# Placement of the weight-piece transposes among the context groups on the tensor engine in the first trip

A Trainium2 kernel in raw Bass, reviewed for correctness before it was run.

## The reference

~~~python
import numpy as np
import jax
import jax.numpy as jnp
def _softmax(x, axis=-1):
    return jax.nn.softmax(x, axis=axis)
def _gelu(x):
    return jax.nn.gelu(x, approximate=True)
def _silu(x):
    return jax.nn.silu(x)
def _sigmoid(x):
    return jax.nn.sigmoid(x)
def _layernorm(x, axis=-1, eps=1e-05):
    m = jnp.mean(x, axis=axis, keepdims=True)
    v = jnp.var(x, axis=axis, keepdims=True)
    return (x - m) / jnp.sqrt(v + eps)
def _scatter_add(tgt, idx, src, axis=0):
    return tgt.at[idx].add(src)
def _segment_sum(src, seg, n):
    return jax.ops.segment_sum(src, seg, n)
kernel_name = 'mk_perceiver_d1_seqx_r2_9a9e29'
def setup_inputs(seed: int=0):
    np.random.seed(seed)
    _w = jnp.asarray
    def _rec_inputs():
        import jax
        import jax.numpy as jnp
        _rk = jax.random.key(seed)
        x = -0.0003929 + 0.9999 * jax.random.normal(jax.random.fold_in(_rk, 1), (16, 64, 512), jnp.float32)
        _lenS = 64 - jax.random.randint(jax.random.fold_in(_rk, 7), (16,), 0, max(1, 64 // 4) + 1, jnp.int32)
        _lenS2 = 1601 - jax.random.randint(jax.random.fold_in(_rk, 8), (16,), 0, max(1, 1601 // 4) + 1, jnp.int32)
        _ctx_1024P = jax.random.normal(jax.random.fold_in(_rk, 11), (16, 16, 512), jnp.float32)
        _ctx_1024c = jax.random.dirichlet(jax.random.fold_in(_rk, 511), 0.3 * jnp.ones((16,), jnp.float32), (16, 1601))
        _ctx_1024t = jnp.einsum('bsk,bkd->bsd', _ctx_1024c, _ctx_1024P)
        _ctx_1024t = _ctx_1024t * jax.lax.rsqrt(jnp.mean(jnp.square(_ctx_1024t)) + 1e-12) * 0.953939
        ctx_1024 = 2.81802e-05 + 1.00001 * (_ctx_1024t + 0.3 * jax.random.normal(jax.random.fold_in(_rk, 611), (16, 1601, 512), jnp.float32))
        return (x, ctx_1024)
    x, ctx_1024 = _rec_inputs()
    def _L0_xattn_setup():
        import jax, jax.numpy as jnp
        import numpy as np
        import math
        D_IN = 512
        D_K = 512
        D_V = 512
        B = 32
        L = 256
        key = jax.random.key(seed)
        ks = jax.random.split(key, 9)
        s = 1.0 / math.sqrt(D_IN)
        return {'Q': jax.random.normal(ks[0], (B, L, D_IN), jnp.float32), 'K': jax.random.normal(ks[1], (B, L, D_IN), jnp.float32), 'V': jax.random.normal(ks[2], (B, L, D_IN), jnp.float32), 'batch_size': B, 'Wq': jax.random.normal(ks[3], (D_K, D_IN), jnp.float32) * s, 'bq': jax.random.normal(ks[4], (D_K,), jnp.float32) * s, 'Wk': jax.random.normal(ks[5], (D_K, D_IN), jnp.float32) * s, 'bk': jax.random.normal(ks[6], (D_K,), jnp.float32) * s, 'Wv': jax.random.normal(ks[7], (D_V, D_IN), jnp.float32) * s, 'bv': jax.random.normal(ks[8], (D_V,), jnp.float32) * s}
    _L0_xattn_all = _L0_xattn_setup()
    _L0_xattn_in = {k: v for k, v in _L0_xattn_all.items() if k in ('Wq', 'bq', 'Wk', 'bk', 'Wv', 'bv')}
    del _L0_xattn_all
    def _L0_attn_setup():
        import jax, jax.numpy as jnp
        import numpy as np
        N_HEAD = 16
        LATENT = 32
        def _rotate_half(x):
            xe = x[..., ::2]
            xo = x[..., 1::2]
            return jnp.stack((-xo, xe), axis=-1).reshape(x.shape)
        def _rope_tables(T, latent_dim, dtype):
            inv_freq = 1.0 / 10000.0 ** (jnp.arange(0, latent_dim, 2, dtype=jnp.float32) / latent_dim)
            t = jnp.arange(T, dtype=jnp.float32)
            freqs = jnp.outer(t, inv_freq)
            cos = jnp.repeat(jnp.cos(freqs), 2, axis=-1)[:, :latent_dim]
            sin = jnp.repeat(jnp.sin(freqs), 2, axis=-1)[:, :latent_dim]
            return (cos.astype(dtype), sin.astype(dtype))
        key = jax.random.key(seed)
        ks = jax.random.split(key, 14)
        C = 512
        hd = C // N_HEAD
        L = LATENT
        s = 0.02
        return {'x': jax.random.normal(ks[0], (4, 1024, C), jnp.float32), 'c_attn_w': jax.random.normal(ks[1], (3 * C, C), jnp.float32) * s, 'c_attn_b': jnp.zeros((3 * C,), jnp.float32), 'q2l_w': jax.random.normal(ks[2], (L, hd), jnp.float32) * s, 'q2l_b': jnp.zeros((L,), jnp.float32), 'kv2l_w': jax.random.normal(ks[3], (L, hd), jnp.float32) * s, 'kv2l_b': jnp.zeros((L,), jnp.float32), 'l2o_w': jax.random.normal(ks[4], (hd, L), jnp.float32) * s, 'l2o_b': jnp.zeros((hd,), jnp.float32), 'wqk_w': jax.random.normal(ks[5], (L, L), jnp.float32) * s, 'wqk_b': jnp.zeros((L,), jnp.float32), 'cproj_w': jax.random.normal(ks[6], (C, C), jnp.float32) * s, 'cproj_b': jnp.zeros((C,), jnp.float32)}
    _L0_attn_all = _L0_attn_setup()
    _L0_attn_in = {k: v for k, v in _L0_attn_all.items() if k in ('c_attn_w', 'c_attn_b', 'q2l_w', 'q2l_b', 'kv2l_w', 'kv2l_b', 'l2o_w', 'l2o_b', 'wqk_w', 'wqk_b', 'cproj_w', 'cproj_b')}
    del _L0_attn_all
    def _L0_ffn_setup():
        import jax, jax.numpy as jnp
        import numpy as np
        QB = 127.0
        EPS = 1e-05
        def _ste(x, q):
            return x + jax.lax.stop_gradient(q - x)
        def bitlinear(x, W, b):
            w_scale = jnp.clip(jnp.mean(jnp.abs(W)), EPS, None)
            Wq = _ste(W, jnp.clip(jnp.round(W / w_scale), -1.0, 1.0) * w_scale)
            x_scale = jnp.clip(jnp.max(jnp.abs(x), axis=-1, keepdims=True), EPS, None)
            xq = _ste(x, jnp.clip(jnp.round(x * (QB / x_scale)), -QB - 1.0, QB) * (x_scale / QB))
            return jnp.einsum('bnd,hd->bnh', xq, Wq) + b
        key = jax.random.key(seed)
        k0, k1, k2 = jax.random.split(key, 3)
        B, N, D = (8, 2048, 512)
        H = int(D * 4.0)
        x = jax.random.normal(k0, (B, N, D), dtype=jnp.float32)
        W1 = jax.random.normal(k1, (H, D), dtype=jnp.float32) * 0.02
        b1 = jnp.zeros((H,), dtype=jnp.float32)
        W2 = jax.random.normal(k2, (D, H), dtype=jnp.float32) * 0.02
        b2 = jnp.zeros((D,), dtype=jnp.float32)
        return {'x': x, 'W1': W1, 'b1': b1, 'W2': W2, 'b2': b2}
    _L0_ffn_all = _L0_ffn_setup()
    _L0_ffn_in = {k: v for k, v in _L0_ffn_all.items() if k in ('W1', 'b1', 'W2', 'b2')}
    del _L0_ffn_all
    return {'x': x, 'ctx_1024': ctx_1024, 'L0_xattn_Wq': _L0_xattn_in['Wq'], 'L0_xattn_bq': _L0_xattn_in['bq'], 'L0_xattn_Wk': _L0_xattn_in['Wk'], 'L0_xattn_bk': _L0_xattn_in['bk'], 'L0_xattn_Wv': _L0_xattn_in['Wv'], 'L0_xattn_bv': _L0_xattn_in['bv'], 'L0_attn_c_attn_w': _L0_attn_in['c_attn_w'], 'L0_attn_c_attn_b': _L0_attn_in['c_attn_b'], 'L0_attn_q2l_w': _L0_attn_in['q2l_w'], 'L0_attn_q2l_b': _L0_attn_in['q2l_b'], 'L0_attn_kv2l_w': _L0_attn_in['kv2l_w'], 'L0_attn_kv2l_b': _L0_attn_in['kv2l_b'], 'L0_attn_l2o_w': _L0_attn_in['l2o_w'], 'L0_attn_l2o_b': _L0_attn_in['l2o_b'], 'L0_attn_wqk_w': _L0_attn_in['wqk_w'], 'L0_attn_wqk_b': _L0_attn_in['wqk_b'], 'L0_attn_cproj_w': _L0_attn_in['cproj_w'], 'L0_attn_cproj_b': _L0_attn_in['cproj_b'], 'L0_ffn_W1': _L0_ffn_in['W1'], 'L0_ffn_b1': _L0_ffn_in['b1'], 'L0_ffn_W2': _L0_ffn_in['W2'], 'L0_ffn_b2': _L0_ffn_in['b2']}
def reference(x, ctx_1024, L0_xattn_Wq, L0_xattn_bq, L0_xattn_Wk, L0_xattn_bk, L0_xattn_Wv, L0_xattn_bv, L0_attn_c_attn_w, L0_attn_c_attn_b, L0_attn_q2l_w, L0_attn_q2l_b, L0_attn_kv2l_w, L0_attn_kv2l_b, L0_attn_l2o_w, L0_attn_l2o_b, L0_attn_wqk_w, L0_attn_wqk_b, L0_attn_cproj_w, L0_attn_cproj_b, L0_ffn_W1, L0_ffn_b1, L0_ffn_W2, L0_ffn_b2):
    import jax
    import jax.numpy as jnp
    def _L0_xattn_ref(Q, K, V, batch_size, Wq, bq, Wk, bk, Wv, bv):
        import jax, jax.numpy as jnp
        import numpy as np
        import math
        D_IN = 512
        D_K = 512
        D_V = 512
        B = 32
        L = 256
        q = jnp.einsum('bld,kd->blk', Q, Wq) + bq
        k = jnp.einsum('bld,kd->blk', K, Wk) + bk
        v = jnp.einsum('bld,vd->blv', V, Wv) + bv
        scale = 1.0 / math.sqrt(q.shape[-1])
        qk = jnp.einsum('bqk,bsk->bqs', q, k) * scale
        weights = jax.nn.softmax(qk, axis=-1)
        out = jnp.einsum('bqs,bsv->bqv', weights, v)
        return out
    def _L0_attn_ref(x, c_attn_w, c_attn_b, q2l_w, q2l_b, kv2l_w, kv2l_b, l2o_w, l2o_b, wqk_w, wqk_b, cproj_w, cproj_b):
        import jax, jax.numpy as jnp
        import numpy as np
        N_HEAD = 16
        LATENT = 32
        def _rotate_half(x):
            xe = x[..., ::2]
            xo = x[..., 1::2]
            return jnp.stack((-xo, xe), axis=-1).reshape(x.shape)
        def _rope_tables(T, latent_dim, dtype):
            inv_freq = 1.0 / 10000.0 ** (jnp.arange(0, latent_dim, 2, dtype=jnp.float32) / latent_dim)
            t = jnp.arange(T, dtype=jnp.float32)
            freqs = jnp.outer(t, inv_freq)
            cos = jnp.repeat(jnp.cos(freqs), 2, axis=-1)[:, :latent_dim]
            sin = jnp.repeat(jnp.sin(freqs), 2, axis=-1)[:, :latent_dim]
            return (cos.astype(dtype), sin.astype(dtype))
        B, T, C = x.shape
        H = N_HEAD
        hd = C // H
        L = q2l_w.shape[0]
        qkv = x @ c_attn_w.T + c_attn_b
        q, k, v = jnp.split(qkv, 3, axis=2)
        def heads(t):
            return t.reshape(B, T, H, hd).transpose(0, 2, 1, 3)
        q, k, v = (heads(q), heads(k), heads(v))
        q_lat = q @ q2l_w.T + q2l_b
        k_lat = k @ kv2l_w.T + kv2l_b
        v_lat = v @ kv2l_w.T + kv2l_b
        cos, sin = _rope_tables(T, L, x.dtype)
        cos = cos[None, None]
        sin = sin[None, None]
        q_lat = q_lat * cos + _rotate_half(q_lat) * sin
        k_lat = k_lat * cos + _rotate_half(k_lat) * sin
        q_for_k = q_lat @ wqk_w.T + wqk_b
        att = jnp.einsum('bhql,bhkl->bhqk', q_for_k, k_lat) * L ** (-0.5)
        causal = jnp.tril(jnp.ones((T, T), dtype=bool))
        att = jnp.where(causal[None, None], att, -jnp.inf)
        att = jax.nn.softmax(att, axis=-1)
        y_lat = jnp.einsum('bhqk,bhkl->bhql', att, v_lat)
        y = y_lat @ l2o_w.T + l2o_b
        y = y.transpose(0, 2, 1, 3).reshape(B, T, C)
        return y @ cproj_w.T + cproj_b
    def _L0_ffn_ref(x, W1, b1, W2, b2):
        import jax, jax.numpy as jnp
        import numpy as np
        QB = 127.0
        EPS = 1e-05
        def _ste(x, q):
            return x + jax.lax.stop_gradient(q - x)
        def bitlinear(x, W, b):
            w_scale = jnp.clip(jnp.mean(jnp.abs(W)), EPS, None)
            Wq = _ste(W, jnp.clip(jnp.round(W / w_scale), -1.0, 1.0) * w_scale)
            x_scale = jnp.clip(jnp.max(jnp.abs(x), axis=-1, keepdims=True), EPS, None)
            xq = _ste(x, jnp.clip(jnp.round(x * (QB / x_scale)), -QB - 1.0, QB) * (x_scale / QB))
            return jnp.einsum('bnd,hd->bnh', xq, Wq) + b
        h = bitlinear(x, W1, b1)
        h = jax.nn.gelu(h, approximate=False)
        return bitlinear(h, W2, b2)
    x = x + _L0_xattn_ref(_layernorm(x, axis=-1), ctx_1024, ctx_1024, 16, L0_xattn_Wq, L0_xattn_bq, L0_xattn_Wk, L0_xattn_bk, L0_xattn_Wv, L0_xattn_bv)
    x = x + _L0_attn_ref(_layernorm(x, axis=-1), L0_attn_c_attn_w, L0_attn_c_attn_b, L0_attn_q2l_w, L0_attn_q2l_b, L0_attn_kv2l_w, L0_attn_kv2l_b, L0_attn_l2o_w, L0_attn_l2o_b, L0_attn_wqk_w, L0_attn_wqk_b, L0_attn_cproj_w, L0_attn_cproj_b)
    x = x + _L0_ffn_ref(_layernorm(x, axis=-1), L0_ffn_W1, L0_ffn_b1, L0_ffn_W2, L0_ffn_b2)
    return x
_drawn_inputs = setup_inputs
def setup_inputs(seed=0):
    import zlib
    import numpy as np
    out = dict(_drawn_inputs(seed))
    spreads = {'L0_attn_c_attn_b': (0.0, 0.8),
     'L0_attn_q2l_b': (0.0, 0.8),
     'L0_attn_kv2l_b': (0.0, 0.8),
     'L0_attn_l2o_b': (0.0, 0.1),
     'L0_attn_wqk_b': (0.0, 0.8),
     'L0_attn_cproj_b': (0.0, 0.1),
     'L0_ffn_b1': (0.0, 0.277),
     'L0_ffn_b2': (0.0, 0.1)}
    factors = {'L0_xattn_bq': 6.108,
     'L0_xattn_bk': 8.0,
     'L0_attn_c_attn_w': 8.0,
     'L0_attn_q2l_w': 8.0,
     'L0_attn_kv2l_w': 8.0,
     'L0_attn_l2o_w': 8.0,
     'L0_attn_wqk_w': 8.0}
    for name, (base, spread) in spreads.items():
        noise = np.random.default_rng([zlib.crc32(name.encode()), seed]).standard_normal(out[name].shape)
        drawn = base * np.exp(spread * noise) if base else spread * noise
        out[name] = jnp.asarray(drawn.astype(out[name].dtype))
    for name, factor in factors.items():
        out[name] = (out[name] * factor).astype(out[name].dtype)
    return out
~~~

## The kernel before

This version passed the check below.

Parts that the change does not touch are left out, as marked.

~~~python
from contextlib import ExitStack
import numpy as np
from concourse import mybir
ALU = mybir.AluOpType
ACT = mybir.ActivationFunctionType
F32 = mybir.dt.float32
BF16 = mybir.dt.bfloat16
F8 = mybir.dt.float8e4
AX_X = mybir.AxisListType.X
P = 128
B, T, D = 16, 64, 512
S = 1601
PAIR = 2
NP = B // PAIR
KC = D // P
H, HD = 16, 32
GH = P // HD
F = 4 * D
FT = S // P
REM = S - FT * P
NT = FT + 1
GT = 2
NG = FT // GT + 1
LOADS = [(0, 4), (4, 8), (8, 12), (12, 13)]
SCALAR_GROUPS = (0, 2, 3, 4, 5, 6)
XSCALE = float(D) ** -0.5
ASCALE = float(HD) ** -0.5
EPS = 1e-5
QB = 127.0
ROUND = 12582912.0
NEG = -1e30
# ... lines 32 to 37 left out
def build(nc, x, ctx, xWq, xbq, xWk, xbk, xWv, xbv, caw, cab, q2lw, q2lb, kv2lw, kv2lb,
# ... lines 39 to 43 left out
    with ExitStack() as stack:
        def sb(name, shape, dt=F32):
            return stack.enter_context(nc.sbuf_tensor(name, shape, dt))
        signals = {}
        def sem(name):
            if name not in signals:
                signals[name] = stack.enter_context(nc.semaphore(name))
# ... lines 51 to 89 left out
        psum = stack.enter_context(nc.psum_tensor("psum", [P, 8, 512], F32))
# ... lines 91 to 142 left out
        WQ, WK, WV, CP, CA = 0, 1, 2, 3, 4
# ... lines 144 to 153 left out
        PIECES = 16
# ... lines 155 to 336 left out
        def _(pe):
# ... lines 338 to 405 left out
            def body(i, c, a, f):
                def claim(name):
# ... lines 408 to 420 left out
                    return tail_bank(name)
                def tern_turn(count=1):
                    for _ in range(count if c == "first" else 0):
                        n = next(pieces)
# ... lines 425 to 433 left out
                                mm = nc.tensor.transpose(tern_bank(n)[:, m, r * P:(r + 1) * P], tern[n % 4][:, at:at + P],
                                                         ident_b[:, :])
                        mm.then_inc(sem("tern_turned"), 1)
                def ctx_transposes(g):
                    if not c:
                        return
                    for b in range(PAIR):
                        if g > 0:
                            pe.wait_ge(sem(f"c_ctxt_{b}"), nth(i, NG, g - 1))
                        for t in group_tiles(g):
                            if b == 0:
                                for q, (t0, _) in enumerate(LOADS):
                                    if t == t0:
                                        pe.wait_ge(sem(f"ctx_in{q}"), (i + 1) * 32)
                            r = rows_of(t)
                            bank = tr_banks[2 * b + t % GT]
                            for k in range(KC):
                                mm = nc.tensor.transpose(bank[:, k * P:k * P + r], ctx_nat[0:r, b, t, k * P:(k + 1) * P],
                                                         ident[0:r, 0:r])
                        mm.then_inc(sem(f"c_tr_{b}"), 1)
                def ctx_scores(g):
                    if not c:
                        return
                    w = group_cols(g)
                    if g >= 2:
                        pe.wait_ge(sem("c_s_free"), nth(i, NG, g - 2))
                    if g == 0:
                        pe.wait_ge(sem("c_qk"), i + 1)
                    for b in range(PAIR):
                        pe.wait_ge(sem(f"c_ctxt_{b}"), nth(i, NG, g))
                    for k in range(KC):
                        for b in range(PAIR):
                            mm = nc.tensor.matmul(s_banks[g % 2][b * T:(b + 1) * T, 0:w], qk_t[:, k, b * T:(b + 1) * T],
                                                  ctx_t_of(b, g)[:, k, 0:w], start=(k == 0), stop=(k == KC - 1))
                    mm.then_inc(sem("c_s"), 1)
                def c_xnt():
                    pe.wait_ge(sem("c_xn"), i + 1)
                    if c != "first":
                        pe.wait_ge(sem("c_x1"), i)
                    transposes(s_banks[1], lambda k: xn[:, k * P:(k + 1) * P], D).then_inc(sem("c_xt"), 1)
                def c_query():
                    pe.wait_ge(sem("c_xt_free"), i + 1)
                    for m in range(KC):
                        mm = product(s_banks[0][:, m * P:(m + 1) * P], lambda k: wqk_fold[:, k, m * P:(m + 1) * P],
                                     lambda k: xn_t[:, k, :])
                    mm.then_inc(sem("c_q"), 1)
                def c_probs():
                    pe.wait_ge(sem("c_exp"), i + 1)
                    for n in range(4):
                        if n == 3 and a:
                            pe.wait_ge(sem("a_v_free"), i)
                        for t in range(4 * n, min(4 * n + 4, NT)):
                            r = rows_of(t)
                            mm = nc.tensor.transpose(tr_banks[n][0:r, (t % 4) * P:(t % 4 + 1) * P],
                                                     scores[:, t * P:t * P + r], ident[:, :])
                        mm.then_inc(sem(f"c_pt{n}"), 1)
                def c_values():
                    for t in range(NT):
                        if t % 4 == 0:
                            pe.wait_ge(sem(f"c_pt{t // 4}_free"), i + 1)
                        r = rows_of(t)
                        for b in range(PAIR):
                            mm = nc.tensor.matmul(s_banks[0][b * T:(b + 1) * T, :], p_t[0:r, t, b * T:(b + 1) * T],
                                                  ctx_nat[0:r, b, t, :], start=(t == 0), stop=(t == NT - 1))
                        for q, (_, t_end) in enumerate(LOADS):
                            if t + 1 == t_end:
                                mm.then_inc(sem(f"c_pv{q}"), 1)
                def c_yt():
                    pe.wait_ge(sem("c_yn"), i + 1)
                    transposes(tr_banks[0], lambda k: y_n[:, k * P:(k + 1) * P], D).then_inc(sem("c_yt"), 1)
                def c_wv():
                    pe.wait_ge(sem("c_yt_free"), i + 1)
                    product(s_banks[1][:, :], lambda k: y_t[:, k, :], lambda k: wv_t[:, k, :]).then_inc(sem("c_o"), 1)
                def f_xqt():
                    bank = claim("f_xqt")[:, :].bitcast(BF16)
                    pe.wait_ge(sem("a_xq"), i - 1)
                    for k in range(KC):
                        mm = nc.tensor.transpose(bank[:, k * P:(k + 1) * P], xq[:, k * P:(k + 1) * P], ident_b[:, :])
                    mm.then_inc(sem("f_xqt"), 1)
                def f_hidden():
                    pe.wait_ge(sem("f_xqt_free"), i - 1)
                    for n in range(4):
                        bank = claim(f"f_h{n}")
                        pe.sem_inc(sem("pe_passed"), 1)
                        product(bank[:, :], lambda k: xq_t[:, k, :],
                                lambda k: w1_t[:, k, n * D:(n + 1) * D]).then_inc(sem("f_h"), 1)
                def f_hqt():
                    pe.wait_ge(sem("f_hq"), i - 1)
                    for n in range(2):
                        bank = claim(f"f_hqt{n}")[:, :].bitcast(BF16)
                        for k in range(8):
                            at = (8 * n + k) * P
                            mm = nc.tensor.transpose(bank[:, k * P:(k + 1) * P], hq[:, at:at + P], ident_b[:, :])
                        mm.then_inc(sem(f"f_hqt{n}"), 1)
                def f_o():
                    bank = claim("f_o")
                    for n in range(2):
                        pe.wait_ge(sem(f"f_hqt{n}_free"), i - 1)
                    pe.sem_inc(sem("pe_passed"), 1)
                    product(bank[:, :], lambda k: hq_t[:, k, :], lambda k: w2_t[:, k, :], F // P).then_inc(sem("f_o"), 1)
                def a_xt():
                    bank = claim("a_xt")
                    pe.wait_ge(sem("c_x1n"), i)
                    transposes(bank, lambda k: x1n[:, k * P:(k + 1) * P], D).then_inc(sem("a_xt"), 1)
                def a_lat(name, r):
                    bank = claim(name)
                    pe.wait_ge(sem("a_xt_free"), i)
                    product(bank[:, :], lambda k: x1n_t[:, k, :],
                            lambda k: wlat_t[:, k, r * D:(r + 1) * D]).then_inc(sem(name), 1)
                def a_values():
                    bank = v_bank
                    pe.wait_ge(sem("a_xt_free"), i)
                    for b in range(PAIR):
                        for k in range(KC):
                            w = wlat_t[:, k, 2 * D:3 * D].rearrange("p (m e l) -> p m e l", e=2, l=HD)
                            for e in range(2):
                                mm = nc.tensor.matmul(bank[e * T:(e + 1) * T, b * D // 2:(b + 1) * D // 2].rearrange("p (m l) -> p m l", l=HD),
                                                      x1n_t[:, k, b * T:(b + 1) * T], w[:, :, e, :],
                                                      start=(k == 0), stop=(k == KC - 1))
                    mm.then_inc(sem("a_v"), 1)
                def a_turn(name, src):
                    bank = claim(name)
                    pe.wait_ge(sem("a_rope"), i)
                    transposes(bank, lambda k: src[:, k * P:(k + 1) * P], D).then_inc(sem(name), 1)
                def a_qf():
                    bank = claim("a_qf")
                    pe.wait_ge(sem("a_qt_free"), i)
                    for k in range(KC):
                        mm = nc.tensor.matmul(bank[:, k * P:(k + 1) * P], wqk_bd[:, :], q_rt[:, k, :], start=True, stop=True)
                    mm.then_inc(sem("a_qf"), 1)
                def a_scores():
                    pe.wait_ge(sem("a_qf_free"), i)
                    for n in range(2):
                        pe.wait_ge(sem(f"a_kt{n}_free"), i)
                    w = GH * T
                    for n in range(KC):
                        if n % 2 == 0:
                            bank = claim(f"a_s{n // 2}")
                        for b in range(PAIR):
                            at = bank[b * T:(b + 1) * T, n % 2 * w:(n % 2 + 1) * w].rearrange("p (g k) -> p g k", g=GH)
                            mm = nc.tensor.matmul(at, qf_t[:, n, b * T:(b + 1) * T], k_bd[:, n, :, b * T:(b + 1) * T],
                                                  start=True, stop=True)
                        if n % 2:
                            mm.then_inc(sem("a_s"), 1)
                def a_probs():
                    pe.wait_ge(sem("a_norm"), i)
                    for n in range(2):
                        bank = claim(f"a_pt{n}")
                        transposes(bank, lambda k: att_two[:, 4 * n + k, :], D).then_inc(sem(f"a_pt{n}"), 1)
                def a_y():
                    bank = claim("a_y")
                    for n in range(2):
                        pe.wait_ge(sem(f"a_pt{n}_free"), i)
                    for k in range(KC):
                        for b in range(PAIR):
                            for e in range(2):
                                two = 2 * k + e
                                at = k * P + b * T
                                mm = nc.tensor.matmul(bank[e * T:(e + 1) * T, at:at + T],
                                                      v_bd[:, b, two, :, :].rearrange("p e l -> p (e l)"),
                                                      att_t[:, two, b * T:(b + 1) * T], start=True, stop=True)
                    mm.then_inc(sem("a_y"), 1)
                def a_o():
                    bank = claim("a_o")
                    pe.wait_ge(sem("a_y_free"), i)
                    product(bank[:, :], lambda k: ya_t[:, k, :], lambda k: wout_t[:, k, :]).then_inc(sem("a_o"), 1)
                pieces = iter(range(PIECES))
                ctx_transposes(0)
                if c:
                    c_xnt()
                ctx_transposes(1)
                if c:
                    c_query()
                ctx_transposes(2)
                if f:
                    f_xqt()
                ctx_scores(0)
                tern_turn()
                if f:
                    f_hidden()
                ctx_scores(1)
                tern_turn()
                ctx_transposes(3)
                ctx_scores(2)
                tern_turn(2)
                ctx_transposes(4)
                if a:
                    a_xt()
                ctx_scores(3)
                tern_turn(2)
                if f:
                    f_hqt()
                ctx_transposes(5)
                tern_turn(2)
                if f:
                    f_o()
                if a:
                    a_lat("a_q", 0)
                    a_lat("a_k", 1)
                ctx_scores(4)
                tern_turn(2)
                ctx_transposes(6)
                ctx_scores(5)
                tern_turn()
                ctx_scores(6)
                tern_turn(3)
                if a:
                    a_values()
                    a_turn("a_qt", q_lat)
                    a_turn("a_kt", k_lat)
                if c:
                    c_probs()
                if a:
                    a_qf()
                    a_scores()
                if c:
                    c_values()
                tern_turn(2)
                if c == "first":
                    for n in range(2):
                        pe.wait_ge(sem(f"tern_out{n}"), PIECES // 2)
                if a:
                    a_probs()
                if c:
                    c_yt()
                if a:
                    a_y()
                if c:
                    c_wv()
                if a:
                    a_o()
            body(0, "first", False, False)
            body(1, True, True, False)
            with pe.Fori(2, NP - 1) as i:
                body(i, True, True, True)
            body(NP - 1, "last", True, True)
            body(NP, False, True, True)
            body(NP + 1, False, False, True)
        @block.scalar
        def _(act):
            def load(dst, src, signal):
                act.dma_start(dst, src).then_inc(sem(signal), 16)
            def row(src, parts=P):
                return src.rearrange("(a n) -> a n", a=1).to_broadcast([parts, src.shape[0]])
            with nc.allow_non_contiguous_dma(reason="bias vectors as columns"):
                load(cols_in[:, 0:4], xbq.rearrange("(k p) -> p k", p=P), "bqk_in")
                load(cols_in[:, 4:8], xbk.rearrange("(k p) -> p k", p=P), "bqk_in")
                load(ident[:, :], ident_in, "ident_in")
                load(rope[:, :, :], rope_in, "consts_in")
                load(mask[:, :], mask_in, "consts_in")
                load(cols_in[:, 8:20], cab.rearrange("(k p) -> p k", p=P), "cols_in")
                for g in range(GH):
                    load(cols_in[g * HD:(g + 1) * HD, 20:21], l2ob.rearrange("(p a) -> p a", a=1), "cols_in")
                    load(small[g * HD:(g + 1) * HD, wqkb_col:wqkb_col + 1], wqkb.rearrange("(p a) -> p a", a=1), "cols_in")
            load(lat_rows[:, 0:HD], row(q2lb), "rows_in")
            load(lat_rows[:, HD:2 * HD], row(kv2lb), "rows_in")
            load(bv_row[:, :], row(xbv), "rows_in")
            load(cpb_row[:, :], row(cpb), "rows_in")
            load(b2_row[:, :], row(b2), "rows_in")
            for n in range(3):
                load(b1_row[:, n * 768:min(F, (n + 1) * 768)], row(b1[n * 768:min(F, (n + 1) * 768)]), "rows_in")
            def abs_block(n):
                slot = slot_of[FFN0 + n]
                act.wait_ge(sem(f"slot_in{slot}"), 16 * slot_of[WV:FFN0 + n + 1].count(slot))
                for m in (2 * n, 2 * n + 1):
                    if m:
                        act.wait_ge(sem("abs_sum"), m)
                    at = slots[slot][:, :, :].rearrange("p k n -> p (k n)")[:, m % 2 * 1024:(m % 2 + 1) * 1024]
                    nc.scalar.activation(abs_junk, at, ACT.Abs, accum_out=abs_sum[:, m:m + 1]).then_inc(sem("abs_sum"), 1)
            abs_at = {("lat", 0): 0, ("lat", 3): 1, ("lat", 6): 2, ("lat", 9): 3, ("wout", 0): 4, ("wout", 1): 5,
                      ("wout", 2): 6, ("bout", 0): 7}
            for u, (kind, n) in enumerate(made):
                if (kind, n) in abs_at:
                    abs_block(abs_at[kind, n])
                if evac_engine(u):
                    continue
                bank = banks[u % 8]
                act.wait_ge(pro_full[0], made_count(kind, n))
                if kind == "bd":
                    nc.scalar.activation(bd_t[:, :, :].rearrange("p m n -> p (m n)"), bank[:, 0:2 * P], ACT.Copy)
                    done = nc.scalar.activation(wqk_bd[:, :], bank[:, 2 * P:3 * P], ACT.Copy)
                else:
                    done = nc.scalar.activation(made_dst(kind, n), bank[:, :], ACT.Copy)
                done.then_inc(pro_free[0], 1)
            def body(i, c, a, f):
                def ctx_out(g):
                    if not c:
                        return
                    if g >= 2:
                        act.wait_ge(sem("c_s"), nth(i, NG, g - 2))
                    for b in range(PAIR):
                        if b == 0 or g in SCALAR_GROUPS:
                            act.wait_ge(sem(f"c_tr_{b}"), nth(i, NG, g))
                            copy_group(nc.scalar, b, g).then_inc(sem(f"c_ctxt_{b}"), 1)
                ctx_out(0)
                if c:
                    act.wait_ge(sem("c_xt"), i + 1)
                    nc.scalar.activation(flat(xn_t), s_banks[1][:, :], ACT.Copy).then_inc(sem("c_xt_free"), 1)
                def tern_out():
                    if c == "first":
                        n = next(pieces)
                        act.wait_ge(sem("tern_turned"), n + 1)
                        nc.scalar.activation(tern_dst(n), tern_bank(n), ACT.Copy, saturate=False).then_inc(sem("tern_out0"), 1)
                pieces = iter(range(0, PIECES, 2))
                ctx_out(1)
                ctx_out(2)
                tern_out()
                tern_out()
                if f:
                    for n in range(4):
                        act.wait_ge(sem("f_h_free"), nth(i - 2, 4, n))
                        nc.scalar.activation(hidden[:, n * D:(n + 1) * D], hidden[:, n * D:(n + 1) * D],
                                             ACT.Gelu).then_inc(sem("f_gelu"), 1)
                ctx_out(3)
                tern_out()
                ctx_out(4)
                tern_out()
                if a:
                    act.wait_ge(sem("a_xt"), i)
                    nc.scalar.activation(flat(x1n_t), tail_bank("a_xt")[:, :], ACT.Copy).then_inc(sem("a_xt_free"), 1)
                if f:
                    act.wait_ge(sem("f_hqt0"), i - 1)
                    nc.scalar.activation(hq_t[:, 0:8, :].rearrange("p k q -> p (k q)"), tail_bank("f_hqt0")[:, :].bitcast(BF16),
                                         ACT.Copy).then_inc(sem("f_hqt0_free"), 1)
                ctx_out(5)
                tern_out()
                tern_out()
                ctx_out(6)
                tern_out()
                if c:
                    act.wait_ge(sem("c_bias"), i + 1)
                    nc.scalar.activation(scores[:, :], scores[:, :], ACT.Exp, bias=col(e_bias), scale=XSCALE,
                                         accum_out=col(e_sum)).then_inc(sem("c_exp"), 1)
                if a:
                    act.wait_ge(sem("a_qt"), i)
                    nc.scalar.activation(flat(q_rt), tail_bank("a_qt")[:, :], ACT.Copy).then_inc(sem("a_qt_free"), 1)
                    act.wait_ge(sem("a_kt"), i)
                    act.wait_ge(sem("a_zero"), i)
                    for g in range(2):
                        done = copy_keys(nc.scalar, g)
                    done.then_inc(sem("a_kt0_free"), 1)
                if c:
                    act.wait_ge(sem("c_pt0"), i + 1)
                    copy_probs(nc.scalar, 0).then_inc(sem("c_pt0_free"), 1)
                if a:
                    act.wait_ge(sem("a_qf"), i)
                    nc.scalar.activation(flat(qf_t), tail_bank("a_qf")[:, :], ACT.Identity,
                                         bias=col(wqkb_col)).then_inc(sem("a_qf_free"), 1)
                if c:
                    act.wait_ge(sem("c_pt2"), i + 1)
                    copy_probs(nc.scalar, 2).then_inc(sem("c_pt2_free"), 1)
                tern_out()
                if a:
                    act.wait_ge(sem("a_max"), i)
                    for h in range(H):
                        done = nc.scalar.activation(att[:, h, :], att[:, h, :], ACT.Exp, bias=col(a_neg + h),
                                                    accum_out=col(a_sum + h))
                    done.then_inc(sem("a_exp"), 1)
                    act.wait_ge(sem("a_pt0"), i)
                    nc.scalar.activation(att_t[:, 0:4, :].rearrange("p m q -> p (m q)"), tail_bank("a_pt0")[:, :],
                                         ACT.Copy).then_inc(sem("a_pt0_free"), 1)
                if c:
                    act.wait_ge(sem("c_yt"), i + 1)
                    nc.scalar.activation(flat(y_t), tr_banks[0][:, :], ACT.Copy).then_inc(sem("c_yt_free"), 1)
                if a:
                    act.wait_ge(sem("a_y"), i)
                    nc.scalar.activation(flat(ya_t), tail_bank("a_y")[:, :], ACT.Copy).then_inc(sem("a_y_free"), 1)
            body(0, "first", False, False)
            body(1, True, True, False)
            with act.Fori(2, NP - 1) as i:
                body(i, True, True, True)
            body(NP - 1, "last", True, True)
            body(NP, False, True, True)
            body(NP + 1, False, False, True)
        @block.vector
        def _(dve):
            vec = nc.vector
            def over_rows(ap, n):
                return ap.unsqueeze(2).to_broadcast([P, ap.shape[1], n])
            def per_head(ap, m):
                return ap.unsqueeze(1).to_broadcast([P, m, ap.shape[1]])
            def step(done, name, pair, per, k):
                done.then_inc(sem(name), 1)
                dve.wait_ge(sem(name), nth(pair, per, k))
            def moments(n, src, value):
                at = ln_cols[n]
                step(vec.bn_stats(col(at, 6), src), f"ln{n}_step", value - 1, 2, 0)
                dve.sem_inc(sem("dve_passed"), 1)
                step(vec.bn_aggr(col(at + 6, 2), col(at, 6)), f"ln{n}_step", value - 1, 2, 1)
                vec.tensor_scalar(col(at + 8), col(at + 7), EPS, None, ALU.add).then_inc(sem(f"ln{n}_var"), 1)
            def normalise(n, src, dst, value, done):
                at = ln_cols[n]
                dve.wait_ge(sem(f"ln{n}_rstd"), value)
                vec.tensor_scalar(dst, src, col(at + 6), col(at + 9), ALU.subtract, ALU.mult).then_inc(sem(done), 1)
            def layer_norm(n, src, dst, value, done):
                moments(n, src, value)
                normalise(n, src, dst, value, done)
            def quantize(name, per, k, src, dst, am, rec, rs, sc, wcol, pair, done):
                step(vec.tensor_scalar(col(am), col(am), EPS, None, ALU.max), name, pair, per, k)
                vec.tensor_scalar(col(sc), col(am), col(wcol), None, ALU.mult)
                step(vec.reciprocal(col(rec), col(am)), name, pair, per, k + 1)
                step(vec.tensor_scalar(col(rs), col(rec), QB, None, ALU.mult), name, pair, per, k + 2)
                step(vec.tensor_scalar(src, src, col(rs), ROUND, ALU.mult, ALU.add), name, pair, per, k + 3)
                vec.tensor_scalar(dst, src, ROUND, QB, ALU.subtract, ALU.min).then_inc(sem(done), 1)
            dve.wait_ge(sem("bqk_in"), 16 * 2)
            vec.tensor_copy(bk_wide, over_rows(cols_in[:, 4:8], P)).then_inc(sem("bk_wide"), 1)
# ... lines 840 to 1070 left out
NAMES = ["x", "ctx_1024", "L0_xattn_Wq", "L0_xattn_bq", "L0_xattn_Wk", "L0_xattn_bk", "L0_xattn_Wv", "L0_xattn_bv",
# ... lines 1072 to 1074 left out
def shape_constants():
# ... lines 1076 to 1078 left out
    sin = np.repeat(np.sin(freqs), 2, axis=1) * np.tile([-1.0, 1.0], HD // 2)
    rope = np.tile(np.stack([cos, sin], axis=1), (PAIR, 1, 1)).astype(np.float32)
    seen = np.arange(T)[None, :] <= np.arange(P)[:, None] % T
    return {"ident": np.eye(P, dtype=np.float32), "rope": rope, "mask": np.where(seen, 0.0, NEG).astype(np.float32)}
def kernel(**inputs):
# ... lines 1084 to 1088 left out
    args = [nc.dram_tensor("in_" + n, a.shape, F32, kind="ExternalInput").ap() for n, a in given.items()]
    out = nc.dram_tensor("out", (B, T, D), F32, kind="ExternalOutput").ap()
# ... lines 1091 to 1094 left out
~~~

## The change

The sixteen ternary-weight pieces are transposed on the tensor engine during the first trip, in the gaps between the context transposes and score groups. This version moves one piece from the slot after `ctx_scores(4)` to the batch after `ctx_scores(6)`. The last context transposes and the last two score groups then start sooner, and the later batch grows from three pieces to four. The total stays at sixteen and the piece order is unchanged.

~~~diff
--- before.py
+++ after.py
@@ -630,14 +630,14 @@
                 if a:
                     a_lat("a_q", 0)
                     a_lat("a_k", 1)
                 ctx_scores(4)
-                tern_turn(2)
+                tern_turn()
                 ctx_transposes(6)
                 ctx_scores(5)
                 tern_turn()
                 ctx_scores(6)
-                tern_turn(3)
+                tern_turn(4)
                 if a:
                     a_values()
                     a_turn("a_qt", q_lat)
                     a_turn("a_kt", k_lat)
~~~

## The check

The check is the build for the chip, then a run in the instruction-level simulator with its race detector on. The run must end, and the outputs must be finite and agree with the reference within bounds. The ways it can end:

A. it passes
B. a data race: two accesses to the same memory (SBUF, PSUM or DRAM) that nothing orders, a PSUM bank conflict among them
C. a semaphore race: a wait that different increments can meet, or an increment or clear that is not ordered with a wait and can change what the wait sees
D. deadlock or hang: instructions wait on each other for ever, whether the build finds the cycle, the simulator stops, or the run times out
E. NaN or inf turns up in an output or on the way
F. wrong values: finite, but they differ from the reference by more than the check allows
G. a read of memory that was never written or still holds another tile's data, or an access out of bounds
H. the build refuses the kernel: no space, an operand or instruction that the hardware rules do not allow, or a check of the builder such as low-precision accumulation
I. the chip stops the program with an error

## The review, before the run

**Scope.** `tern_turn` acts only for `c == "first"`, so only `body(0, "first", False, False)` changes. The steady loop and the tail trips are unaffected.

**Piece count on PE.** Before, the calls took 1, 1, 2, 2, 2, 2, 1, 3, 2, which is 16. Now they take 1, 1, 2, 2, 2, 1, 1, 4, 2, which is also 16. `next(pieces)` therefore never runs out, and the final wait on `tern_out{n}` for `PIECES // 2` still matches eight increments per evacuating engine. Pieces are taken in the same order, so the `tern[n % 4]` rotation and the `tern_bank(n)` sequence are unchanged.

**Which piece lands where.** After `ctx_transposes(5)`, PE has issued pieces 0 to 7.
- Before: 8 and 9 after `ctx_scores(4)`, 10 after `ctx_scores(5)`, then 11 to 13 after `ctx_scores(6)`.
- Now: 8 after `ctx_scores(4)`, 9 after `ctx_scores(5)`, then 10 to 13 after `ctx_scores(6)`.

`mm.then_inc(sem("tern_turned"), 1)` fires once per piece. When PE reaches `ctx_scores(6)`, `tern_turned` can be at most 10, where it used to reach 11.

**ACT's order against that.** ACT takes the even pieces from `iter(range(0, PIECES, 2))`, and its program order was not edited. It takes 0 and 2 after `ctx_out(2)`, 4 after `ctx_out(3)`, 6 after `ctx_out(4)`, 8 and 10 after `ctx_out(5)`, and then runs `ctx_out(6)`. Each piece begins with `act.wait_ge(sem("tern_turned"), n + 1)`. Piece 10 therefore needs `tern_turned` at 11 before ACT can move on to `ctx_out(6)`.

**What PE needs from ACT.** `NT` is 13 and `NG` is 12 // 2 + 1 = 7, so group 6 is the last group and is real work. `ctx_scores(6)` waits for `pe.wait_ge(sem(f"c_ctxt_{b}"), nth(i, NG, g))` on both `b`, which is the seventh increment in trip 0. Those increments come from `copy_group(nc.scalar, b, g).then_inc(sem(f"c_ctxt_{b}"), 1)`. `SCALAR_GROUPS` contains 6, so ACT makes both copies of group 6. Even without that, the `b == 0` copy always belongs to ACT.

**The cycle.**
- PE stands in `ctx_scores(6)` with `tern_turned` at 10, waiting for ACT's `ctx_out(6)`.
- ACT stands in the `tern_out` for piece 10, waiting for `tern_turned` at 11.
- Piece 10 comes after `ctx_scores(6)` in PE's stream.

Each engine runs its own stream in order, so neither wait can be passed. No other visible code increments either semaphore in its place; DVE takes no part in the group 6 copies. The earlier version met the wait with exactly 11, so it had no slack for moving even one piece.

**Other waits checked.**
- `ctx_transposes(6)` needs group 5 copied, and ACT does that in `ctx_out(5)` before piece 8. Safe.
- `ctx_scores(5)` needs the same copies. Its `c_s_free` wait for group 3 is untouched.
- `ctx_out(6)` itself waits for `c_s` of group 4, which PE issues earlier. Safe once reached.
- ACT's pieces 0 to 8 need at most 9 turned. PE supplies piece 8 right after `ctx_scores(4)`, before it needs anything from `ctx_out(6)`. Safe.
- Pieces 12 and 14 come after `ctx_out(6)` on ACT, so they would not block group 6.

**Races, memory and numerics.** No operand, bank, shape or dtype changes. The elided waits inside `tern_turn` are tied to the piece number, as far as the visible lines show. Nothing suggests a new race before the stall, nor a build refusal on operand rules. No output is produced, so values do not come into question.

**Least trusted place.** The `tern_turn()` between `ctx_scores(5)` and `ctx_scores(6)`, set against the two consecutive `tern_out()` calls before `ctx_out(6)` on ACT.

Chances: A 2%, B 1%, C 1%, D 94%, E 0.5%, F 0.5%, G 0.5%, H 0.5%, I 0%.

Forecast: D

## The result

The version deadlocked.

~~~text
DeadlockException: Deadlock detected!
simulate(): machine quiescent with 10 timeline(s) still parked — deadlock:
  core 0 I-117: parked on SemWait { wait: SyncWait { sync_type: semaphore, id: 128, ant_name: Some("c_pv0"), wait_mode: sem_ge_imm, wait_value: Some(1), wait_reg: None }, receive_overhead_ns: 0 }
  core 0 I-251: parked on SemWait { wait: SyncWait { sync_type: semaphore, id: 140, ant_name: Some("tern_turned"), wait_mode: sem_ge_imm, wait_value: Some(16), wait_reg: None }, receive_overhead_ns: 35 }
  core 0 I-253: parked on DeviceAcquire { device: Engine { engine: Pool, component: WAIT_STAGE }, role: OTHER, parts: DeviceParts { mask: 65535, mode: 0 } }
  core 0 I-255: parked on DeviceAcquire { device: Engine { engine: Pool, component: WAIT_STAGE }, role: OTHER, parts: DeviceParts { mask: 65535, mode: 0 } }
  core 0 I-257: parked on DeviceAcquire { device: Engine { engine: Pool, component: WAIT_STAGE }, role: OTHER, parts: DeviceParts { mask: 65535, mode: 0 } }
  core 0 I-2671: parked on SemWait { wait: SyncWait { sync_type: semaphore, id: 140, ant_name: Some("tern_turned"), wait_mode: sem_ge_imm, wait_value: Some(11), wait_reg: None }, receive_overhead_ns: 8 }
  core 0 I-2673: parked on DeviceAcquire { device: Engine { engine: Activation, component: WAIT_STAGE }, role: OTHER, parts: DeviceParts { mask: 65535, mode: 0 } }
  core 0 I-3207: parked on SemWait { wait: SyncWait { sync_type: semaphore, id: 166, ant_name: Some("c_s"), wait_mode: sem_ge_imm, wait_value: Some(7), wait_reg: None }, receive_overhead_ns: 7 }
  core 0 I-3209: parked on DeviceAcquire { device: Engine { engine: DVE, component: WAIT_STAGE }, role: OTHER, parts: DeviceParts { mask: 65535, mode: 0 } }
  core 0 I-860: parked on SemWait { wait: SyncWait { sync_type: semaphore, id: 161, ant_name: Some("c_ctxt_0"), wait_mode: sem_ge_imm, wait_value: Some(7), wait_reg: None }, receive_overhead_ns: 12 }
  Core 0: PE waits for ACT, ACT waits for PE.
  The program has branches, so an instruction said to be still to come may never run.
  Core 0: PE is stuck at I-860 (EventSemaphore, just before kernel.py:466): c_ctxt_0 (Sem161) is 6 and must be >= 7. ACT I-2674 (Activation, kernel.py:202) would add 1, but comes 2 instructions after I-2671, where ACT is stuck; 21 more instructions would add to it.
  Core 0: ACT is stuck at I-2671 (Activation, kernel.py:736): tern_turned (Sem140) is 10 and must be >= 11. PE I-878 (Matmult, kernel.py:434) would add 1, but comes 17 instructions after I-860, where PE is stuck; 5 more instructions would add to it.
[cut]
~~~

## The repair

A later version passed the same check. Against the failing version:

~~~diff
--- before.py
+++ after.py
@@ -751,20 +751,20 @@
                 if a:
                     act.wait_ge(sem("a_xt"), i)
                     nc.scalar.activation(flat(x1n_t), tail_bank("a_xt")[:, :], ACT.Copy).then_inc(sem("a_xt_free"), 1)
                 if f:
                     act.wait_ge(sem("f_hqt0"), i - 1)
                     nc.scalar.activation(hq_t[:, 0:8, :].rearrange("p k q -> p (k q)"), tail_bank("f_hqt0")[:, :].bitcast(BF16),
                                          ACT.Copy).then_inc(sem("f_hqt0_free"), 1)
                 ctx_out(5)
                 tern_out()
+                ctx_out(6)
                 tern_out()
-                ctx_out(6)
                 tern_out()
                 if c:
                     act.wait_ge(sem("c_bias"), i + 1)
                     nc.scalar.activation(scores[:, :], scores[:, :], ACT.Exp, bias=col(e_bias), scale=XSCALE,
                                          accum_out=col(e_sum)).then_inc(sem("c_exp"), 1)
                 if a:
                     act.wait_ge(sem("a_qt"), i)
                     nc.scalar.activation(flat(q_rt), tail_bank("a_qt")[:, :], ACT.Copy).then_inc(sem("a_qt_free"), 1)
                     act.wait_ge(sem("a_kt"), i)
~~~

## Why

**The lines.** The change acts only in `body(0, "first", False, False)`, because `tern_turn` loops `for _ in range(count if c == "first" else 0)`. It took one piece from the slot after `ctx_scores(4)` and added it to `tern_turn(4)` after `ctx_scores(6)`. The total stayed at sixteen.

**Tensor engine order.** The calls issue these pieces, counted from zero:
- 0 after `ctx_scores(0)` and 1 after `ctx_scores(1)`
- 2, 3 after `ctx_scores(2)` and 4, 5 after `ctx_scores(3)`
- 6, 7 after `ctx_transposes(5)`
- 8 after `ctx_scores(4)` and 9 after `ctx_scores(5)`
- 10 to 13 after `ctx_scores(6)`, and 14, 15 after `c_values`

Each piece ends in `mm.then_inc(sem("tern_turned"), 1)`, so ten increments exist when the engine enters `ctx_scores(6)`. Before the change there were eleven.

**Scalar engine order.** `iter(range(0, PIECES, 2))` gives it the even pieces. It takes 0 and 2 after `ctx_out(2)`, 4 after `ctx_out(3)`, 6 after `ctx_out(4)`, and 8 and 10 after `ctx_out(5)`. Only then comes `ctx_out(6)`. Piece 10 waits at `act.wait_ge(sem("tern_turned"), n + 1)`, which is 11.

**The cycle.** Four places, in code order on their engines:
- Tensor: first the wait in `ctx_scores(6)`, `pe.wait_ge(sem(f"c_ctxt_{b}"), nth(i, NG, g))`, then piece 10.
- Scalar: first the wait for piece 10, then `ctx_out(6)`, whose `copy_group(nc.scalar, b, g).then_inc(sem(f"c_ctxt_{b}"), 1)` gives the seventh increment.

Each engine's next increment lies behind its own wait. The tool reports these values: "c_ctxt_0 (Sem161) is 6 and must be >= 7" on the tensor engine, and "tern_turned (Sem140) is 10 and must be >= 11" on the scalar engine.

The other semaphore waits listed are downstream. The wait for `c_s` at 7 needs the end of `ctx_scores(6)`. The wait for `tern_turned` at 16 needs the last piece. The wait for `c_pv0` needs `c_values`, which comes later on the tensor engine.

**The repair.** It keeps the new tensor order and edits the scalar one: `ctx_out(6)` now stands between the two `tern_out()` calls that follow `ctx_out(5)`. The scalar engine then needs no piece later than 8 before group 6. Piece 8 is issued right after `ctx_scores(4)`, before anything that depends on `ctx_out(6)`.

`ctx_out(6)` waits for the group 6 transposes and for the group 4 scores, both earlier on the tensor engine than `ctx_scores(6)`. With group 6 copied, `ctx_scores(6)` proceeds, piece 10 follows, and the scalar engine takes piece 10 afterwards. The edge that closed the cycle is gone, so this is a cure. The later version passed the check.

All of the printed diff belongs to the cure: it is one moved call, and the remaining lines are context. Outside the first trip it changes no order, since `tern_out` does nothing there.

Putting the tensor order back also works, since the version before the change passed. The left-out waits in `tern_turn` and the vector engine's share of the pieces cannot be checked line by line. The report as printed names no cycle through them. How much time the new tensor order saves is not shown.

## On a chip

Yes, it would hang there too, though no chip run is shown: each engine waits on a semaphore whose next increment comes later in the other engine's program. The Trainium skill's "TensorE: Matmul & The Clock Gate" says the scalar engine's queue is strict first-in-first-out and that the tensor engine may only pull weight loads ahead while matmuls stay in program order. The increments missing here ride on a transpose (a matmul in transpose mode) and on scalar-engine copies, so neither can overtake; "Debugging Trainium Hangs" lists an unsatisfiable set of waits as a cause of kernel hangs.

## The review in hindsight

The review was right, in both the letter and the cause. The deciding step was to number the pieces on both engines and compare them at one point: "When PE reaches `ctx_scores(6)`, `tern_turned` can be at most 10", against piece 10 on the scalar engine, which "needs `tern_turned` at 11 before ACT can move on to `ctx_out(6)`".

It then closed the loop the other way by showing that group 6 is copied by the scalar engine, from `SCALAR_GROUPS` and from the `b == 0` rule. The tool printed the same two semaphores with the same numbers. It also did not stop at the unchanged total of sixteen, and it noticed that the earlier version met the wait exactly, with nothing to spare. The waits it called safe agree with the repaired version, which kept the tensor order and passed.

## What to carry to other kernels

When work is moved on one engine's stream, the total number of increments can stay right while a wait on another engine loses the increment it needs in time. At each wait that the moved work crosses, count what has been signalled by then and compare it with what the other engine must consume before it can release that wait. If the earlier order met a wait exactly, moving one of the counted increments behind it calls for another change, for example a move on the consuming engine, as the repair did with `ctx_out(6)`.
